# A change to a kernel

A Trainium2 kernel in raw Bass. Each change is traced through the code before it is run; then its result is given, and at the end why.

## The inputs

From the reference program:

~~~python
kernel_name = 'mk_adj_preln_d1_adj_256_1eaeac'
_drawn_inputs = setup_inputs
def setup_inputs(seed: int = 0):
    np.random.seed(seed)
    _w = jnp.asarray
    def _rec_inputs():
        import jax
        import jax.numpy as jnp
        _gk = jax.random.key(seed)
        x = -0.0005207 + 1.001 * jax.random.normal(jax.random.fold_in(_gk, 1), (8, 2048, 256), jnp.float32)
        _w = (1.0 + jnp.arange(2048, dtype=jnp.float32)) ** -0.5
        _w = _w / _w.mean()
        _pij = jnp.clip(0.00390625 * _w[:, None] * _w[None, :], 0.0, 1.0)
        _a = jax.random.uniform(jax.random.fold_in(_gk, 2), (8, 2048, 2048)) < _pij
        adj = _a.astype(jnp.int32)
        return x, adj
    x, adj = _rec_inputs()
    def _L0_gnn_setup():
        import jax, jax.numpy as jnp
        import numpy as np
        B, N, D = (8, 1024, 256)
        H, HO = (4, 64)
        T = 5
        NEG = -1000000000.0
        EPS = 1e-06
        key = jax.random.key(seed)
        ks = jax.random.split(key, 6)
        nodes_embed = jax.random.normal(ks[0], (B, N, D), dtype=jnp.float32)
        node_adj = jax.random.randint(ks[1], (B, N, N), 0, T + 1)
        W = jax.random.normal(ks[2], (H, D, HO), dtype=jnp.float32) * (1.0 / np.sqrt(D))
        a_src = jax.random.normal(ks[3], (H, T, HO), dtype=jnp.float32) * 0.1
        a_dst = jax.random.normal(ks[4], (H, T, HO), dtype=jnp.float32) * 0.1
        bias = jnp.zeros((H, HO), dtype=jnp.float32)
        ln_gamma = jnp.ones((H, HO), dtype=jnp.float32)
        ln_beta = jnp.zeros((H, HO), dtype=jnp.float32)
        return {'nodes_embed': nodes_embed, 'node_adj': node_adj, 'W': W, 'a_src': a_src, 'a_dst': a_dst, 'bias': bias, 'ln_gamma': ln_gamma, 'ln_beta': ln_beta}
    _L0_gnn_all = _L0_gnn_setup()
    _L0_gnn_in = {k: v for k, v in _L0_gnn_all.items() if k in ('W', 'a_src', 'a_dst', 'bias', 'ln_gamma', 'ln_beta', )}
    del _L0_gnn_all
    return {
        "x": x,
        "adj": adj,
        "L0_gnn_W": _L0_gnn_in["W"],
        "L0_gnn_a_src": _L0_gnn_in["a_src"],
        "L0_gnn_a_dst": _L0_gnn_in["a_dst"],
        "L0_gnn_bias": _L0_gnn_in["bias"],
        "L0_gnn_ln_gamma": _L0_gnn_in["ln_gamma"],
        "L0_gnn_ln_beta": _L0_gnn_in["ln_beta"],
    }
def setup_inputs(seed=0):
    import zlib
    import numpy as np
    out = dict(_drawn_inputs(seed))
    spreads = {'L0_gnn_bias': (0.0, 0.1), 'L0_gnn_ln_gamma': (1.0, 0.2), 'L0_gnn_ln_beta': (0.0, 0.1)}
    factors = {}
    for name, (base, spread) in spreads.items():
        noise = np.random.default_rng([zlib.crc32(name.encode()), seed]).standard_normal(out[name].shape)
        drawn = base * np.exp(spread * noise) if base else spread * noise
        out[name] = jnp.asarray(drawn.astype(out[name].dtype))
    for name, factor in factors.items():
        out[name] = (out[name] * factor).astype(out[name].dtype)
    return out
~~~

## The kernel

This version passes the check below. Parts that the changes do not touch are left out, as marked.

~~~python
from contextlib import ExitStack
import concourse.bass as bass
from concourse import mybir
P = 128
HEADS, HEAD_DIM, TYPES = 4, 64, 5
DIM = HEADS * HEAD_DIM
KC = DIM // P
AUG = HEAD_DIM + 1
PROJ = 2 * HEADS * TYPES
SRC, DST = 0, HEADS * TYPES
GCOLS = HEADS * 4 * AUG
UNIT_TILES = 4
UNIT = UNIT_TILES * P
# ... lines 14 to 17 left out
START = 24
def done(n):
    return n + START + 1
def freed(n, depth):
    return n + START + 1 - depth
# ... lines 23 to 29 left out
AX = mybir.AxisListType
def build(nc, x, adj, W, a_src, a_dst, bias, gamma, beta, out):
    batches, nodes, _ = x.shape
    tiles = nodes // P
    all_tiles = batches * tiles
    units = all_tiles // UNIT_TILES
    batch_units = tiles // UNIT_TILES
    groups = tiles // 4
# ... lines 38 to 40 left out
    h_dram = nc.dram_tensor("h_rows", (batches * nodes, DIM), F32).ap()
    uv_dram = nc.dram_tensor("uv_rows", (batches * nodes, GCOLS), F16).ap()
    score_dram = nc.dram_tensor("score_rows", (batches * nodes, PROJ), F32).ap()
    scoreT_dram = nc.dram_tensor("score_cols", (PROJ, batches * nodes), F32).ap()
    hsum_dram = nc.dram_tensor("h_sum", (batches, 2 * HEADS * AUG), F16).ap()
    keep = ExitStack()
    with keep:
        def sb(stack, name, shape, dt):
            return stack.enter_context(nc.sbuf_tensor(name, shape, dt))
        def ps(stack, name, shape, dt):
            return stack.enter_context(nc.psum_tensor(name, shape, dt))
        def sem(stack, name):
            return stack.enter_context(nc.semaphore(name))
# ... lines 54 to 59 left out
        neg_d = sb(keep, "neg_d", [P, batches * HEADS * tiles], F32)
# ... lines 61 to 65 left out
        with ExitStack() as early:
            wx = sb(early, "wx", [P, KC, DIM + PROJ], F32)
            setup_block(nc, sb, ps, sem, W, a_src, a_dst, bias, gamma, beta, wx, ident16, ident32,
                        bias_b, gamma_b, beta_b, eps, extremes, sum_aa)
            rows_block(nc, sb, ps, sem, batches, tiles, groups, x_rows, wx, ident32, rho, neg_d,
                       eps, extremes, h_dram, uv_dram, score_dram, scoreT_dram, hsum_dram)
        edges_block(nc, sb, ps, sem, batches, tiles, units, batch_units, x_rows, adj_rows, out_rows,
# ... lines 73 to 75 left out
        general_block(nc, sb, ps, sem, batches, tiles, all_tiles, x_rows, adj_rows, out_rows, h_dram,
                      score_dram, scoreT_dram, ident32, bias_b, gamma_b, beta_b, eps, verdict)
def setup_block(nc, sb, ps, sem, W, a_src, a_dst, bias, gamma, beta, wx, ident16, ident32,
                bias_b, gamma_b, beta_b, eps, extremes, sum_aa):
    with ExitStack() as s:
        a_t = sb(s, "a_t", [P, HEADS // 2, PROJ], F32)
# ... lines 82 to 88 left out
        with nc.Block() as block:
            @block.sync
            def _(sp):
                for h in range(HEADS):
                    sp.dma_start(wx[:, :, h * HEAD_DIM:(h + 1) * HEAD_DIM],
                                 W[h].rearrange("(k p) e -> p k e", p=P)).then_inc(loaded, 16)
                sp.wait_ge(a_clear, 1)
                for first, a in ((SRC, a_src), (DST, a_dst)):
                    for h in range(HEADS):
                        row, col = (h % 2) * HEAD_DIM, first + h * TYPES
                        with nc.allow_non_contiguous_dma(reason="1280 numbers, once"):
                            sp.dma_start(a_t[row:row + HEAD_DIM, h // 2, col:col + TYPES],
# ... lines 101 to 120 left out
            def _(pe):
# ... lines 122 to 130 left out
                for k in range(KC):
                    for pair in range(HEADS // 2):
                        last = nc.tensor.matmul(v_ps[:, k, 0:PROJ], w_t[:, pair, k, :],
# ... lines 134 to 137 left out
            def _(dve):
                dve.wait_ge(transposed, 1)
                nc.vector.tensor_copy(w_t[:], w_ps[:]).then_inc(w_ready, 1)
                dve.wait_ge(projected, 1)
                nc.vector.tensor_copy(wx[:, :, DIM:DIM + PROJ], v_ps[:, :, 0:PROJ])
def rows_block(nc, sb, ps, sem, batches, tiles, groups, x_rows, wx, ident32, rho, neg_d, eps,
               extremes, h_dram, uv_dram, score_dram, scoreT_dram, hsum_dram):
# ... lines 145 to 152 stand in the diff
        score = [sb(s, f"score{q}", [P, tiles, PROJ], F32) for q in (0, 1)]
        scoreT = [sb(s, f"scoreT{q}", [PROJ, span], F32) for q in (0, 1)]
        stats = sb(s, "stats", [P, tiles, 6], F32)
        mean_var = sb(s, "mean_var", [P, tiles, 2], F32)
        deviation = sb(s, "deviation", [P, tiles], F32)
        rstd = [sb(s, f"rstd{q}", [P, tiles], F32) for q in (0, 1)]
        shift = [sb(s, f"shift{q}", [P, tiles], F32) for q in (0, 1)]
        normed = [sb(s, f"normed{i}", [P, DIM], F32) for i in range(4)]
        normed_t = [sb(s, f"normed_t{i}", [P, KC, 4 * P], F32) for i in (0, 1)]
        u_exp = sb(s, "u_exp", [P, tiles, HEADS], F32)
        v_exp = sb(s, "v_exp", [P, tiles, HEADS], F32)
        whole = [sb(s, f"whole{i}", [P, HEADS, 2 * AUG], F32) for i in range(4)]
# ... lines 165 to 171 stand in the diff
        sum_ps = ps(s, "sum_ps", [P, 512], F32)
        ones_made = sem(s, "ones_made")
        stats_done, mv_done, dev_done = sem(s, "stats_done"), sem(s, "mv_done"), sem(s, "dev_done")
        rstd_done, shift_done = sem(s, "rstd_done"), sem(s, "shift_done")
# ... lines 176 to 184 stand in the diff
        sum_stored, passed = sem(s, "sum_stored"), sem(s, "passed")
        STORES = HEADS + 2
        def lagging(b, q, slot, lag, slots):
            if slot >= lag:
                return None if isinstance(b, int) and b == batches else (b, q, slot - lag)
            return None if isinstance(b, int) and b == 0 else (b - 1, 1 - q, slot - lag + slots)
        def all_batches(engine, slots_of_batch):
            for q in (0, 1):
                slots_of_batch(q, q)
            if steps > 2:
                with engine.Fori(1, steps - 1) as i:
                    for q in (0, 1):
                        slots_of_batch(2 * i + q, q)
            if steps > 1:
                for q in (0, 1):
                    slots_of_batch(batches - 2 + q, q)
            slots_of_batch(batches, 0)
        def is_at(b, last):
            return isinstance(b, int) and b == last
        with nc.Block() as block:
            @block.gpsimd
# ... lines 206 to 212 stand in the diff
                nc.gpsimd.memset(ones[:], 1.0)
# ... lines 214 to 225 stand in the diff
                    rows = x_rows[bass.ds(b * span, span), :].rearrange("(t p) d -> p t d", p=P)
                    sp.dma_start(xt[q][:], rows).then_inc(x_loaded[q], 16)
                def store_uv(b, g):
                    sp.wait_ge(lo_done, done(tiles * b + 4 * g + 3))
                    four = uv_dram[bass.ds(b * span + g * 4 * P, 4 * P), :]
                    sp.dma_start(four.rearrange("(t p) c -> p t c", p=P),
                                 parts[g % 2][:].rearrange("p t h l e -> p t (h l e)")
                                 ).then_inc(uv_stored[g % 2], 16)
                def store_rows(b, q):
                    rows = bass.ds(b * span, span)
                    sp.wait_ge(h_copied, done(tiles * b + tiles - 1))
                    for h in range(HEADS):
                        cols = slice(h * HEAD_DIM, (h + 1) * HEAD_DIM)
                        sp.dma_start(h_dram[rows, cols].rearrange("(t p) e -> p t e", p=P),
                                     haug[q][:, :, h, 0:HEAD_DIM]).then_inc(rows_stored[q], 16)
                    sp.wait_ge(e_copied, done(tiles * b + tiles - 1))
                    sp.dma_start(score_dram[rows, :].rearrange("(t p) c -> p t c", p=P),
                                 score[q][:]).then_inc(rows_stored[q], 16)
                    wait_apart(sp, sT_copied, done(groups * b + groups - 1), passed)
                    sp.dma_start(scoreT_dram[:, rows], scoreT[q][:]).then_inc(rows_stored[q], 16)
                def store_sum(b):
                    sp.wait_ge(sum_copied, done(b))
                    sp.dma_start(hsum_dram[bass.ds(b, 1), :], hsum[:].rearrange("o l c -> o (l c)")
                                 ).then_inc(sum_stored, 16)
                def slots(b, q):
                    if not (is_at(b, batches - 1) or is_at(b, batches)):
                        sp.wait_ge(normed_done, done(tiles * b - 1))
                        load(b + 1, 1 - q)
                    if not is_at(b, 0):
                        store_uv(b - 1, 0)
                        store_rows(b - 1, 1 - q)
                        store_uv(b - 1, 1)
                        store_sum(b - 1)
                        for g in range(2, groups):
                            store_uv(b - 1, g)
                load(0, 0)
                all_batches(sp, slots)
                for q in (0, 1):
                    sp.wait_ge(rows_stored[q], 16 * (START + STORES * steps))
                    sp.wait_ge(uv_stored[q], 16 * (START + batches * groups // 2))
                sp.wait_ge(sum_stored, 16 * (START + batches))
            @block.scalar
            def _(act):
                def take_deviation(b):
                    act.wait_ge(mv_done, done(b))
                    act.wait_ge(rstd_done, freed(b, 1))
                    nc.scalar.activation(deviation[:], mean_var[:, :, 1], ACT.Sqrt,
                                         bias=eps[:, 0:1]).then_inc(dev_done, 1)
                def norm(b, q, t):
                    if t == 0:
                        act.wait_ge(shift_done, done(b))
                    act.wait_ge(transposed, freed(pairs * b + t // 2, 2))
                    nc.scalar.activation(normed[t % 4][:], xt[q][:, t, :], ACT.Relu,
                                         scale=rstd[q][:, t:t + 1], bias=shift[q][:, t:t + 1]
                                         ).then_inc(normed_done, 1)
                def copy_h(b, q, t):
                    if t == 0:
                        act.wait_ge(rows_stored[q], 16 * (b // 2 * STORES + START))
                        act.wait_ge(sum_made, freed(b, 2))
                    act.wait_ge(h_made, done(tiles * b + t))
                    nc.scalar.activation(
# ... lines 287 to 292 stand in the diff
                    for first, scale, to in (
                            (DST, 1.0, u_exp[:, t:t + 4, :]), (DST, 0.01, v_exp[:, t:t + 4, :]),
                            (SRC, 0.99, rho[:, bass.ds(b * tiles + t, 4), :])):
                        last = nc.scalar.activation(
                            to, score[q][:, t:t + 4, first:first + HEADS * TYPES:TYPES], ACT.Exp,
                            scale=scale)
                    last.then_inc(exps_done, 1)
                def split_hi(b, q, t):
                    if t % 4 == 0:
                        act.wait_ge(uv_stored[t // 4 % 2], 16 * (groups // 2 * b + t // 8 + START))
                    act.wait_ge(whole_done, done(tiles * b + t))
                    nc.scalar.activation(parts[t // 4 % 2][:, t % 4, :, 0, :],
                                         whole[t % 4][:], ACT.Copy).then_inc(hi_done, 1)
                def slots(b, q):
                    for t in range(tiles):
                        if not is_at(b, batches):
                            norm(b, q, t)
# ... lines 310 to 315 stand in the diff
                        at_hi = lagging(b, q, t, HI_LAG, tiles)
                        if at_hi:
                            split_hi(*at_hi)
                        if t == tiles - 2 and not (is_at(b, batches - 1) or is_at(b, batches)):
                            take_deviation(b + 1)
                take_deviation(0)
                all_batches(act, slots)
            @block.tensor
            def _(pe):
                def transpose_pair(b, r):
                    pe.wait_ge(normed_done, done(tiles * b + 2 * r + 1))
                    pe.wait_ge(t_copied, freed(pairs * b + r, 2))
# ... lines 328 to 333 left out
                def product(b, t):
                    pe.wait_ge(t_copied, done(pairs * b + t // 2))
                    pe.wait_ge(e_copied, freed(tiles * b + t, 4))
                    for k in range(KC):
                        last = nc.tensor.matmul(
                            h_ps[t % 4][:, 0:DIM + PROJ],
                            normed_t[t // 4 % 2][:, k, t % 4 * P:(t % 4 + 1) * P],
                            wx[:, k, :], start=k == 0, stop=k == KC - 1)
                    last.then_inc(h_made, 1)
                def scores_across(b, g):
                    pe.wait_ge(sT_copied, freed(groups * b + g, 1))
                    for k in range(KC):
                        last = nc.tensor.matmul(sT_ps[0:PROJ, :], wx[:, k, DIM:DIM + PROJ],
# ... lines 347 to 361 stand in the diff
                            transpose_pair(b, r)
                        at_h = lagging(b, q, r, PRODUCT_LAG, pairs)
                        if at_h:
                            for t in (2 * at_h[2], 2 * at_h[2] + 1):
# ... lines 366 to 375 stand in the diff
            def _(dve):
                def take_stats(b, q, t):
                    if t == 0:
                        dve.wait_ge(x_loaded[q], 16 * done(b // 2))
                    for one in range(t, t + 4):
                        last = nc.vector.bn_stats(stats[:, one, :], xt[q][:, one, :])
                    last.then_inc(stats_done, 1)
                def take_mean_var(b, t):
                    wait_apart(dve, stats_done, done(groups * b + t // 4), passed)
                    for one in range(t, t + 4):
                        last = nc.vector.bn_aggr(mean_var[:, one, :], stats[:, one, :])
                    if t == tiles - 4:
                        last.then_inc(mv_done, 1)
                def invert_deviation(b, q):
                    dve.wait_ge(dev_done, done(b))
                    dve.wait_ge(normed_done, freed(tiles * b, tiles + 1))
# ... lines 392 to 397 left out
                def copy_transposed(b, r):
                    g = r // 2
                    dve.wait_ge(transposed, done(pairs * b + r))
                    dve.wait_ge(sT_made, freed(groups * b + g, 2))
                    nc.vector.tensor_copy(normed_t[g % 2][:, :, r % 2 * 2 * P:(r % 2 + 1) * 2 * P],
                                          t_ps[r % 2][:]).then_inc(t_copied, 1)
                def copy_score(b, q, t):
                    if t == 0:
                        dve.wait_ge(rows_stored[q], 16 * (b // 2 * STORES + START))
# ... lines 407 to 416 stand in the diff
                    dve.wait_ge(lo_done, freed(tiles * b + t, 4))
                    for n, factor in ((0, u_exp), (1, v_exp)):
                        last = nc.vector.scalar_tensor_tensor(
                            out=whole[t % 4][:, :, n * AUG:(n + 1) * AUG], in0=haug[q][:, t, :, :],
# ... lines 421 to 446 stand in the diff
                            score[q][:, :, first:first + HEADS * TYPES:TYPES].rearrange("p t h -> p h t"),
# ... lines 448 to 454 stand in the diff
                    inside = not is_at(b, batches)
                    next_too = inside and not is_at(b, batches - 1)
# ... lines 457 to 481 stand in the diff
                            if r >= 3 and r - 3 < groups:
                                take_mean_var(b + 1, 4 * (r - 3))
                            if r == pairs - 1:
                                invert_deviation(b + 1, 1 - q)
                    if next_too:
                        take_shift(b + 1, 1 - q)
                for g in range(groups):
                    take_stats(0, 0, 4 * g)
                for g in range(groups):
# ... lines 491 to 493 left out
                all_batches(dve, slots)
def edges_block(nc, sb, ps, sem, batches, tiles, units, batch_units, x_rows, adj_rows, out_rows,
# ... lines 496 to 504 left out
    with ExitStack() as s:
# ... lines 506 to 510 left out
        uv = sb(s, "uv", [P, 2 * tiles, HEADS, 4 * AUG], F16)
        hsum = sb(s, "hsum_b", [P, 2 * 2 * HEADS * AUG], F16)
# ... lines 513 to 515 left out
        seg = [sb(s, f"seg{i}", [P, UNIT_TILES, 4 * AUG], F32) for i in (0, 1)]
        av = [sb(s, f"av{i}", [P, UNIT_TILES, HEADS, AUG], F32) for i in (0, 1)]
        both = sb(s, "both", [P, UNIT_TILES, 2 * AUG], F32)
        num = sb(s, "num", [P, UNIT_TILES, AUG], F32)
        rden = sb(s, "rden", [P, UNIT_TILES], F32)
        o = sb(s, "o", [P, UNIT_TILES, HEAD_DIM], F32)
        sq = sb(s, "sq", [P, UNIT_TILES, HEAD_DIM], F32)
# ... lines 523 to 545 left out
        def over(t, n=HEAD_DIM):
            return t.unsqueeze(2).to_broadcast([P, UNIT_TILES, n])
        def row_of_head(row, h):
            cols = row[:, h * HEAD_DIM:(h + 1) * HEAD_DIM]
            return cols.unsqueeze(1).to_broadcast([P, UNIT_TILES, HEAD_DIM])
        with nc.Block() as block:
            @block.gpsimd
            def _(pool):
                for one in (cast_done, a_turned, at_done, unit_ready, degree_done, lone_done, av_made,
                            av_copied, step_done, masks_done, m_made, chunk_used, m_copied, folded,
                            av_used, h_used, centred, squared, var_done, dev_done, y_based, y_done):
                    pool.sem_inc(one, START)
                for one in (*edge_loaded, *own_loaded, *s_loaded, *y_stored, uv_loaded):
                    pool.sem_inc(one, 16 * START)
                with pool.Fori(0, units // 2) as i:
                    for q in (0, 1):
                        pool.wait_ge(own_loaded[q], 16 * (2 * i + 2 + START))
                        nc.gpsimd.tensor_tensor(y[q][:], y[q][:],
                                                beta_b[:].unsqueeze(1).to_broadcast([P, UNIT_TILES, DIM]),
                                                ALU.add).then_inc(y_based, 1)
            @block.sync
            def _(sp):
# ... lines 568 to 575 left out
                def load_uv(g):
                    q, part = g // batch_units % 2, g % batch_units
                    rows = uv_dram[bass.ds(g % units * UNIT, UNIT), :]
                    to = uv[:, bass.ds(q * tiles + part * UNIT_TILES, UNIT_TILES), :, :]
                    sp.dma_start(to.rearrange("p t h c -> p t (h c)"),
                                 rows.rearrange("(t p) c -> p t c", p=P)).then_inc(uv_loaded, 16)
                    width = 2 * HEADS * AUG // batch_units
                    row = hsum_dram[bass.ds(g // batch_units % batches, 1), bass.ds(part * width, width)]
# ... lines 584 to 590 left out
                def unit(k, q, first):
                    sp.wait_ge(m_made, done(k // batch_units * tiles * UNIT_TILES - 1))
                    sp.wait_ge(uv_loaded, 16 * (2 * (k + batch_units) + START))
                    load_uv(k + batch_units)
                    sp.wait_ge(h_used, freed(HEADS * k, HEADS + 1))
                    sp.dma_start(h_own[q][:], unit_rows(h_dram, k)).then_inc(own_loaded[q], 16)
                    sp.wait_ge(y_stored[q], 16 * (k // 2 + START))
# ... lines 598 to 618 left out
                with sp.Fori(1, units // 2) as i:
# ... lines 620 to 622 left out
                for q in (0, 1):
                    sp.wait_ge(y_stored[q], 16 * (START + units // 2))
            @block.scalar
            def _(act):
                def cast(m, slot):
                    act.wait_ge(edge_loaded[slot], 16 * done(m // 2))
                    act.wait_ge(a_turned, freed(2 * m + 1, 4))
                    nc.scalar.activation(a_row[slot][:].rearrange("p t c -> p (t c)"), edge[slot][:],
                                         ACT.Copy, accum_out=degree[:, bass.ds(m, 1)]
                                         ).then_inc(cast_done, 1)
                def take_at(m, parity, it, half):
                    if it == 0 and half == 0:
                        act.wait_ge(masks_done, freed(chunks * m, chunks * HEADS + 1))
# ... lines 636 to 641 left out
                def mark_lone(n, slot):
                    act.wait_ge(degree_done, done(n))
                    act.wait_ge(av_made, freed(n, 2))
                    nc.scalar.activation(lone[slot][:], ident16[:], ACT.Relu, bias=neg_degree[slot][:]
                                         ).then_inc(lone_done, 1)
                def take_av(n, parity, it):
                    if it == 0:
                        act.wait_ge(av_used, freed(n, HEADS + 1))
                    act.wait_ge(av_made, done(n))
                    nc.scalar.activation(av[parity][:, it, :, :].rearrange("p h e -> p (h e)"),
                                         av_ps[it % 2][:, 0:HEADS * AUG], ACT.Copy
                                         ).then_inc(av_copied, 1)
                def compare(p, parity, h, c):
# ... lines 655 to 658 left out
                    act.wait_ge(masks_done, freed(chunks * p + c, chunks))
# ... lines 660 to 664 left out
                def take_products(p, h, it):
                    act.wait_ge(m_made, done(UNIT_TILES * p + it))
                    if it == 0:
                        act.wait_ge(folded, freed(p, 2))
                    src = m_ps[it][:, 0:4 * AUG].rearrange("p (l u e) -> p l u e", l=2, u=2)
                    dst = seg[h % 2][:, it, :].rearrange("p (l u e) -> p l u e", l=2, u=2)
                    nc.scalar.activation(dst[:, :, 0, :], src[:, :, 0, :], ACT.Copy,
                                         scale=rho[:, bass.ds(p // HEADS * UNIT_TILES + it, 1), h])
                    nc.scalar.activation(dst[:, :, 1, :], src[:, :, 1, :], ACT.Copy
# ... lines 674 to 677 left out
                def head_deviation(g):
                    act.wait_ge(var_done, done(g))
                    nc.scalar.activation(stat[:, 2, :], stat[:, 1, :], ACT.Sqrt, bias=eps[:, 1:2],
                                         scale=1.0 / HEAD_DIM).then_inc(dev_done, 1)
# ... lines 682 to 715 left out
                if passes > 2 * body:
                    with act.Fori(1, passes // body - 1) as r:
# ... lines 718 to 724 left out
            def _(pe):
                def transpose(m, i, half):
                    if half == 0:
                        pe.wait_ge(cast_done, done(m))
                    pe.wait_ge(at_done, freed(2 * m + half, 2))
# ... lines 730 to 733 left out
                def multiply_a(n, i, q):
                    parity, it = i // UNIT_TILES % 2, i % UNIT_TILES
                    pe.wait_ge(av_copied, freed(n, 2))
                    pe.wait_ge(at_done, done(2 * n + 1))
                    out = av_ps[it % 2][:, 0:HEADS * AUG]
                    for j in range(tiles):
                        for part in (0, 1):
                            v = slice((2 * part + 1) * AUG, (2 * part + 2) * AUG)
# ... lines 742 to 745 left out
                    for part in (0, 1):
                        first = (2 * q + part) * HEADS * AUG
                        last = nc.tensor.matmul(out, lone[it % 2][:], hsum[:, first:first + HEADS * AUG],
                                                start=False, stop=part == 1)
                    last.then_inc(av_made, 1)
                def multiply_m(p, i, it, q):
                    h = i % HEADS
                    pe.wait_ge(m_copied, freed(UNIT_TILES * p + it, UNIT_TILES))
                    for j in range(tiles):
                        if it == 0 and j % 4 == 0:
                            pe.wait_ge(masks_done, done(chunks * p + j // 4))
                        last = nc.tensor.matmul(m_ps[it][:, 0:4 * AUG],
# ... lines 758 to 766 left out
                pe.wait_ge(uv_loaded, 16 * (2 * batch_units + START))
                for n in range(AV_AHEAD):
                    multiply_a(n, n, 0)
                with pe.Fori(0, batches // 2) as r:
                    for i in range(2 * tiles):
# ... lines 772 to 779 left out
                        if (i + AV_AHEAD) % tiles == 0:
                            pe.wait_ge(uv_loaded, 16 * (2 * batch_units * (2 * r + q + 2) + START))
# ... lines 782 to 784 left out
            def _(dve):
# ... lines 786 to 790 left out
                def finish_steps(g, i):
# ... lines 792 to 795 left out
                    def fold_parts():
                        dve.wait_ge(m_copied, done(UNIT_TILES * g + UNIT_TILES - 1))
                        nc.vector.tensor_tensor(both[:], seg[h % 2][:, :, 0:2 * AUG],
                                                seg[h % 2][:, :, 2 * AUG:4 * AUG], ALU.add
                                                ).then_inc(folded, 1)
                    def add_av():
# ... lines 802 to 804 left out
                        nc.vector.tensor_tensor(num[:], both[:, :, 0:AUG], av[parity][:, :, h, :], ALU.add
                                                ).then_inc(av_used, 1)
                    def subtract_mv():
                        dve.wait_ge(av_used, done(g))
                        nc.vector.tensor_tensor(num[:], num[:], both[:, :, AUG:2 * AUG], ALU.subtract
                                                ).then_inc(fin_step, 1)
                    def invert():
                        own(1)
                        nc.vector.reciprocal(rden[:], num[:, :, HEAD_DIM]).then_inc(fin_step, 1)
                    def divide():
                        own(2)
                        nc.vector.tensor_tensor(o[:], num[:, :, 0:HEAD_DIM], over(rden[:]), ALU.mult
                                                ).then_inc(fin_step, 1)
                    def add_bias():
                        own(3)
                        nc.vector.tensor_tensor(o[:], o[:], row_of_head(bias_b, h), ALU.add
                                                ).then_inc(fin_step, 1)
                    def relu_add_h():
                        own(4)
                        if h == 0:
                            dve.wait_ge(own_loaded[parity], 16 * (2 * (g // body) + 2 + START))
                        nc.vector.scalar_tensor_tensor(
                            out=o[:], in0=o[:], scalar=0.0,
                            in1=h_own[parity][:, :, h * HEAD_DIM:(h + 1) * HEAD_DIM],
                            op0=ALU.max, op1=ALU.add).then_inc(h_used, 1)
                    def head_sum():
                        dve.wait_ge(h_used, done(g))
                        nc.vector.tensor_reduce(stat[:, 0, :], o[:], axis=AX.X, op=ALU.add
                                                ).then_inc(fin_step, 1)
                    def centre():
                        own(5)
                        nc.vector.scalar_tensor_tensor(out=o[:], in0=over(stat[:, 0, :]),
                                                       scalar=1.0 / HEAD_DIM, in1=o[:],
                                                       op0=ALU.mult, op1=ALU.subtract).then_inc(centred, 1)
                    def variance():
                        dve.wait_ge(squared, done(g))
                        nc.vector.tensor_reduce(stat[:, 1, :], sq[:], axis=AX.X, op=ALU.add
# ... lines 842 to 854 left out
                    def add_to_y():
                        own(8)
                        cols = y[parity][:, :, h * HEAD_DIM:(h + 1) * HEAD_DIM]
                        if h == 0:
                            dve.wait_ge(y_based, done(g // HEADS))
                        nc.vector.tensor_tensor(cols, cols, o[:], ALU.add).then_inc(y_done, 1)
# ... lines 861 to 863 left out
                def turn(p, i, finish):
# ... lines 865 to 868 left out
                    if h == 0:
                        dve.wait_ge(at_done, done(2 * (UNIT_TILES * k + UNIT_TILES - 1) + 1))
                        nc.vector.tensor_tensor(sum_aa[:], sum_aa[:], squares[parity][:], ALU.add)
# ... lines 872 to 874 left out
                    for c in range(chunks):
                        if c < chunks - 1:
                            dve.wait_ge(chunk_used, freed((chunks - 1) * p + c, 2 * (chunks - 1)))
                        else:
                            dve.wait_ge(m_made, freed(UNIT_TILES * p + UNIT_TILES - 1, 2 * UNIT_TILES))
                        if c in by_act:
# ... lines 881 to 885 left out
                            for one in next(at_step) + next(at_step):
                                one()
# ... lines 888 to 890 left out
                        for j in range(4 * c, 4 * c + 4):
                            last = nc.vector.scalar_tensor_tensor(
# ... lines 893 to 897 left out
                            for one in next(at_step):
                                one()
                def negate_degree(n, slot):
                    dve.wait_ge(cast_done, done(n))
                    dve.wait_ge(lone_done, freed(n, 2))
# ... lines 903 to 910 left out
                with dve.Fori(1, passes // body) as r:
                    for i in range(body):
                        turn(r * body + i, i, True)
                for g in (passes - 2, passes - 1):
                    for steps in finish_steps(g, g % body):
                        for one in steps:
                            one()
def verdict_block(nc, sb, ps, sem, all_tiles, extremes, degree, sum_aa, verdict):
    with ExitStack() as s:
# ... lines 920 to 925 left out
        with nc.Block() as block:
            @block.vector
            def _(dve):
                nc.vector.tensor_reduce(sums[:, 0:1], degree[:, 0:all_tiles], axis=AX.X, op=ALU.add)
                nc.vector.tensor_reduce(sums[:, 1:2], sum_aa[:], axis=AX.X, op=ALU.add).then_inc(summed, 1)
# ... lines 931 to 939 left out
                nc.vector.tensor_reduce(all_good[:], good[:], axis=AX.XY, op=ALU.min).then_inc(step, 1)
# ... lines 941 to 943 left out
            def _(pool):
# ... lines 945 to 948 left out
                nc.gpsimd.partition_all_reduce(total[:], sums[:], P, bass.bass_isa.ReduceOp.add
                                               ).then_inc(reduced, 1)
def general_block(nc, sb, ps, sem, batches, tiles, all_tiles, x_rows, adj_rows, out_rows, h_dram,
                  score_dram, scoreT_dram, ident32, bias_b, gamma_b, beta_b, eps, verdict):
    span = tiles * P
    with ExitStack() as s:
# ... lines 955 to 959 left out
        h_head = sb(s, "g_h_head", [P, tiles, HEAD_DIM], F32)
        source = sb(s, "g_source", [P, PROJ], F32)
# ... lines 962 to 980 left out
        def over_head(t):
            return t.unsqueeze(2).to_broadcast([P, HEADS, HEAD_DIM])
        with nc.Block() as block:
            @block.sync
            def _(sp):
                wrong = sp.value_load(verdict[0:1, 0:1], min_val=0, max_val=1)
                with sp.If(wrong > 0):
                    for one in (head_done, product_done):
                        sp.sem_inc(one, 1)
                    sp.sem_inc(y_stored, 16)
                    with sp.Fori(0, all_tiles) as n:
                        rows = bass.ds(n * P, P)
                        b = n // tiles
                        sp.wait_ge(y_stored, 16 * n + 16)
                        for to, row in ((edge, adj_rows), (source, score_dram), (h_own, h_dram),
                                        (x_own, x_rows)):
                            sp.dma_start(to[:], row[rows, :]).then_inc(own_loaded, 16)
                        for h in range(HEADS):
# ... lines 999 to 1004 left out
                            sp.dma_start(h_head[:],
                                         h_dram[bass.ds(b * span, span), h * HEAD_DIM:(h + 1) * HEAD_DIM]
                                         .rearrange("(t p) e -> p t e", p=P)).then_inc(head_loaded, 16)
                        sp.wait_ge(y_done, n + 1)
                        sp.dma_start(out_rows[rows, :], o[:]).then_inc(y_stored, 16)
# ... lines 1010 to 1012 left out
            def _(act):
                wrong = act.value_load(verdict[0:1, 0:1], min_val=0, max_val=1)
                with act.If(wrong > 0):
                    with act.Fori(0, all_tiles) as n:
                        for h in range(HEADS):
# ... lines 1018 to 1021 left out
                            for quarter in range(tiles // 4):
                                cols = slice(4 * quarter, 4 * quarter + 4)
                                last = nc.scalar.activation(probs_t[:, cols, :], t_ps[:, cols, :], ACT.Copy)
                            last.then_inc(turned_copied, 1)
                        act.wait_ge(var_done, n + 1)
                        nc.scalar.activation(hstat[:, 2, :], hstat[:, 1, :], ACT.Sqrt, bias=eps[:, 1:2],
                                             scale=1.0 / HEAD_DIM).then_inc(dev_done, 1)
                act.nop()
            @block.tensor
            def _(pe):
                wrong = pe.value_load(verdict[0:1, 0:1], min_val=0, max_val=1)
                with pe.If(wrong > 0):
                    with pe.Fori(0, all_tiles) as n:
                        for h in range(HEADS):
# ... lines 1036 to 1043 left out
                            for j in range(tiles):
                                last = nc.tensor.matmul(o_ps[:, 0:HEAD_DIM], probs_t[:, j, :],
# ... lines 1046 to 1050 left out
            def _(dve):
# ... lines 1052 to 1054 left out
                with dve.If(wrong > 0):
                    with dve.Fori(0, all_tiles) as n:
# ... lines 1057 to 1062 left out
                        for h in range(HEADS):
                            dve.wait_ge(head_loaded, 16 * HEAD * (HEADS * n + h + 1))
                            for t in range(TYPES):
# ... lines 1066 to 1069 left out
                                link(nc.vector.scalar_tensor_tensor(
                                    out=to[:] if t == 0 else to, in0=target[:, t, :],
                                    scalar=source[:, col:col + 1], in1=match[:], op0=ALU.add, op1=ALU.mult))
                                if t:
                                    link(nc.vector.tensor_tensor(weight[:], weight[:], target[:, t, :],
                                                                 ALU.add))
# ... lines 1076 to 1078 left out
                            link(nc.vector.scalar_tensor_tensor(out=weight[:], in0=match[:],
                                                                scalar=NO_EDGE, in1=weight[:],
                                                                op0=ALU.mult, op1=ALU.add))
                            nc.vector.tensor_reduce(neg_max[:], weight[:], axis=AX.X, op=ALU.max,
# ... lines 1083 to 1085 left out
                            nc.vector.tensor_scalar(o[:, h * HEAD_DIM:(h + 1) * HEAD_DIM],
                                                    o_ps[:, 0:HEAD_DIM], inv_sum[:], None, ALU.mult
# ... lines 1088 to 1105 left out
                        nc.vector.tensor_tensor(o[:], o[:], x_own[:], ALU.add).then_inc(y_done, 1)
# ... lines 1107 to 1126 left out
~~~

## The check

Each version is built for the chip and then run in the instruction-level simulator with its race detector on. The run must end, and the outputs must be finite and agree with the reference within bounds. A version can fail by a data race, a semaphore race, a deadlock, NaN or inf, wrong values, a read of memory that it has not written, or a refusal by the build. The simulator fills memory that was never written with NaN and refuses most reads of bytes that still belong to an earlier tile. The race detector takes semaphore waits and drains, with what follows from them, as order. Queue order serves between TensorE's matmuls and transposes, except in the row-tile case below; on another engine it does not order a compute instruction's write after an earlier compute instruction's read, whatever the distance. It also counts as data races, when nothing orders them, two engines on one PSUM bank and 32-partition quadrant, reads included; two matmuls from different row tiles of one tiling mode into one bank and quadrant; and two Pool instructions in which different Q7 cores both read or both write the same 16 partitions, the cores being counted from each operand's start partition. A wait on an engine's compute instruction covers its earlier compute instructions. Most reads of SBUF or PSUM bytes last written under another tensor's name are refused, padding included.

## Change 1, to the kernel above

~~~diff
--- before.py
+++ after.py
@@ -145,8 +145,8 @@
     pairs = tiles // 2
     steps = batches // 2
     span = tiles * P
-    COPY_LAG, EXP_LAG, HI_LAG = 4, 9, 12
-    PRODUCT_LAG, SCORE_LAG, ACROSS_LAG, SUM_LAG, UV_LAG = 1, 2, 3, 3, 5
+    COPY_LAG, ACROSS_LAG, EXP_LAG, HI_LAG = 4, 7, 9, 12
+    PRODUCT_LAG, SCORE_LAG, SUM_LAG, UV_LAG = 1, 2, 3, 5
     with ExitStack() as s:
         xt = [sb(s, f"xt{q}", [P, tiles, DIM], F32) for q in (0, 1)]
         haug = [sb(s, f"haug{q}", [P, tiles, HEADS, AUG], F32) for q in (0, 1)]
@@ -165,7 +165,9 @@
         parts = [sb(s, f"parts{i}", [P, 4, HEADS, 2, 2 * AUG], F16) for i in (0, 1)]
         ones = sb(s, "ones", [P, 1], F32)
         hsum = sb(s, "hsum", [1, 2, HEADS * AUG], F16)
+        tile_sum = [sb(s, f"tile_sum{q}", [P, HEADS * AUG], F32) for q in (0, 1)]
         batch_max = sb(s, "batch_max", [P, 3, HEADS], F32)
+        pair_max = sb(s, "pair_max", [P, pairs, HEADS], F32)
         t_ps = [ps(s, f"t_ps{i}", [P, KC, 2 * P], F32) for i in (0, 1)]
         h_ps = [ps(s, f"h_ps{i}", [P, 512], F32) for i in range(4)]
         sT_ps = ps(s, "sT_ps", [P, 4 * P], F32)
@@ -176,9 +178,11 @@
         normed_done, transposed = sem(s, "normed_done"), sem(s, "transposed")
         t_copied, h_made, h_copied = sem(s, "t_copied"), sem(s, "h_made"), sem(s, "h_copied")
         e_copied, sT_made, sT_copied = sem(s, "e_copied"), sem(s, "sT_made"), sem(s, "sT_copied")
-        sum_made, sum_copied = sem(s, "sum_made"), sem(s, "sum_copied")
+        tiles_added, sum_made, sum_copied = (sem(s, "tiles_added"), sem(s, "sum_made"),
+                                             sem(s, "sum_copied"))
         exps_done, whole_done = sem(s, "exps_done"), sem(s, "whole_done")
         hi_done, lo_done, max_done = sem(s, "hi_done"), sem(s, "lo_done"), sem(s, "max_done")
+        pair_max_done = sem(s, "pair_max_done")
         x_loaded = [sem(s, f"x_loaded{q}") for q in (0, 1)]
         rows_stored = [sem(s, f"rows_stored{q}") for q in (0, 1)]
         uv_stored = [sem(s, f"uv_stored{i}") for i in (0, 1)]
@@ -206,7 +210,8 @@
             def _(pool):
                 for one in (stats_done, mv_done, dev_done, rstd_done, shift_done, normed_done,
                             transposed, t_copied, h_made, h_copied, e_copied, sT_made, sT_copied,
-                            sum_made, sum_copied, exps_done, whole_done, hi_done, lo_done, max_done):
+                            tiles_added, sum_made, sum_copied, exps_done, whole_done, hi_done, lo_done, max_done,
+                            pair_max_done):
                     pool.sem_inc(one, START)
                 for one in (*x_loaded, *rows_stored, *uv_stored, sum_stored):
                     pool.sem_inc(one, 16 * START)
@@ -214,12 +219,31 @@
                 for q in (0, 1):
                     last = nc.gpsimd.memset(haug[q][:, :, :, HEAD_DIM:AUG], 1.0)
                 last.then_inc(ones_made, 1)
-                with pool.Fori(0, batches) as b:
+                def split_lo(b, q, t):
+                    pool.wait_ge(hi_done, done(tiles * b + t))
+                    nc.gpsimd.tensor_tensor(parts[t // 4 % 2][:, t % 4, :, 1, :], whole[t % 4][:],
+                                            parts[t // 4 % 2][:, t % 4, :, 0, :],
+                                            ALU.subtract).then_inc(lo_done, 1)
+                def add_tile(b, q, t):
+                    rows = haug[q][:].rearrange("p t h e -> p t (h e)")
+                    pool.wait_ge(h_copied, done(tiles * b + t))
+                    if t == 0:
+                        return
+                    if t == 1:
+                        pool.wait_ge(sum_made, freed(b, 2))
+                    else:
+                        pool.wait_ge(tiles_added, done((tiles - 1) * b + t - 2))
+                    nc.gpsimd.tensor_tensor(tile_sum[q][:], rows[:, 0, :] if t == 1 else tile_sum[q][:],
+                                            rows[:, t, :], ALU.add).then_inc(tiles_added, 1)
+                def slots(b, q):
                     for t in range(tiles):
-                        pool.wait_ge(hi_done, done(tiles * b + t))
-                        nc.gpsimd.tensor_tensor(parts[t // 4 % 2][:, t % 4, :, 1, :], whole[t % 4][:],
-                                                parts[t // 4 % 2][:, t % 4, :, 0, :],
-                                                ALU.subtract).then_inc(lo_done, 1)
+                        at_sum = lagging(b, q, t, COPY_LAG, tiles)
+                        if at_sum:
+                            add_tile(*at_sum)
+                        at_lo = lagging(b, q, t, HI_LAG, tiles)
+                        if at_lo:
+                            split_lo(*at_lo)
+                all_batches(pool, slots)
             @block.sync
             def _(sp):
                 def load(b, q):
@@ -287,6 +311,12 @@
                         haug[q][:, t, :, 0:HEAD_DIM],
                         h_ps[t % 4][:, 0:DIM].rearrange("p (h e) -> p h e", h=HEADS),
                         ACT.Copy).then_inc(h_copied, 1)
+                def copy_across(b, q, g):
+                    if g == 0:
+                        act.wait_ge(rows_stored[q], 16 * (b // 2 * STORES + START))
+                    act.wait_ge(sT_made, done(groups * b + g))
+                    nc.scalar.activation(scoreT[q][:, g * 4 * P:(g + 1) * 4 * P], sT_ps[0:PROJ, :],
+                                         ACT.Copy).then_inc(sT_copied, 1)
                 def exponentials(b, q, t):
                     act.wait_ge(e_copied, done(tiles * b + t + 3))
                     act.wait_ge(whole_done, freed(tiles * b + t + 3, tiles))
@@ -310,6 +340,9 @@
                         at_h = lagging(b, q, t, COPY_LAG, tiles)
                         if at_h:
                             copy_h(*at_h)
+                        at_across = lagging(b, q, t, ACROSS_LAG, tiles)
+                        if at_across and at_across[2] % 4 == 0:
+                            copy_across(at_across[0], at_across[1], at_across[2] // 4)
                         at_exp = lagging(b, q, t, EXP_LAG, tiles)
                         if at_exp and at_exp[2] % 4 == 0:
                             exponentials(*at_exp)
@@ -347,15 +380,11 @@
                                                 normed_t[g % 2][:, k, :], start=k == 0,
                                                 stop=k == KC - 1)
                     last.then_inc(sT_made, 1)
-                def add_to_sum(b, q, t):
-                    pe.wait_ge(h_copied, done(tiles * b + t))
-                    if t == 0:
-                        pe.wait_ge(sum_copied, freed(b, 1))
-                    one = nc.tensor.matmul(sum_ps[0:1, 0:HEADS * AUG], ones[:],
-                                           haug[q][:, t, :, :].rearrange("p h e -> p (h e)"),
-                                           start=t == 0, stop=t == tiles - 1)
-                    if t == tiles - 1:
-                        one.then_inc(sum_made, 1)
+                def add_rows(b, q):
+                    pe.wait_ge(tiles_added, done((tiles - 1) * b + tiles - 2))
+                    pe.wait_ge(sum_copied, freed(b, 1))
+                    nc.tensor.matmul(sum_ps[0:1, 0:HEADS * AUG], ones[:], tile_sum[q][:], start=True,
+                                     stop=True).then_inc(sum_made, 1)
                 def slots(b, q):
                     for r in range(pairs):
                         if not is_at(b, batches):
@@ -366,10 +395,8 @@
                                 product(at_h[0], t)
                             if at_h[2] % 2 == 1:
                                 scores_across(at_h[0], at_h[2] // 2)
-                        at_sum = lagging(b, q, r, SUM_LAG, pairs)
-                        if at_sum:
-                            for t in (2 * at_sum[2], 2 * at_sum[2] + 1):
-                                add_to_sum(at_sum[0], at_sum[1], t)
+                        if r == SUM_LAG and not is_at(b, 0):
+                            add_rows(b - 1, 1 - q)
                 pe.wait_ge(ones_made, 1)
                 all_batches(pe, slots)
             @block.vector
@@ -407,10 +434,6 @@
                     dve.wait_ge(h_copied, done(tiles * b + t))
                     nc.vector.tensor_copy(score[q][:, t, :], h_ps[t % 4][:, DIM:DIM + PROJ]
                                           ).then_inc(e_copied, 1)
-                def copy_across(b, q, g):
-                    dve.wait_ge(sT_made, done(groups * b + g))
-                    nc.vector.tensor_copy(scoreT[q][:, g * 4 * P:(g + 1) * 4 * P], sT_ps[0:PROJ, :]
-                                          ).then_inc(sT_copied, 1)
                 def make_uv(b, q, t):
                     if t % 4 == 0:
                         dve.wait_ge(exps_done, done(groups * b + t // 4))
@@ -421,26 +444,33 @@
                             scalar=SCALE, in1=factor[:, t, :].unsqueeze(2).to_broadcast([P, HEADS, AUG]),
                             op0=ALU.mult, op1=ALU.mult)
                     last.then_inc(whole_done, 1)
+                def take_pair_max(b, q, r):
+                    dve.wait_ge(h_copied, done(tiles * b + 2 * r + 1))
+                    if r == 0:
+                        dve.wait_ge(max_done, done(3 * b - 1))
+                    nc.vector.tensor_reduce(
+                        pair_max[:, r, :],
+                        haug[q][:, 2 * r:2 * r + 2, :, 0:HEAD_DIM].rearrange("p t h e -> p h t e"),
+                        axis=AX.XY, op=ALU.max, apply_absolute_value=True).then_inc(pair_max_done, 1)
                 def take_sum(b):
                     dve.wait_ge(sum_made, done(b))
                     dve.wait_ge(sum_stored, 16 * (b + START))
                     nc.vector.tensor_copy(hsum[:, 0, :], sum_ps[0:1, 0:HEADS * AUG]).then_inc(max_done, 1)
                 def take_sum_lo(b):
-                    dve.wait_ge(max_done, done(3 * b))
+                    dve.wait_ge(max_done, done(3 * b + 1))
                     nc.vector.tensor_tensor(hsum[:, 1, :], sum_ps[0:1, 0:HEADS * AUG], hsum[:, 0, :],
                                             ALU.subtract).then_inc(sum_copied, 1)
                 def take_batch_max(b, q):
                     dve.wait_ge(e_copied, done(tiles * b + tiles - 1))
                     dve.wait_ge(max_done, done(3 * b - 1))
-                    dve.wait_ge(h_copied, done(tiles * b + tiles - 1))
+                    dve.wait_ge(pair_max_done, done(pairs * b + pairs - 1))
                     nc.vector.tensor_scalar(
                         neg_d[:, bass.ds(b * (HEADS * tiles), HEADS * tiles)].rearrange(
                             "p (h t) -> p h t", h=HEADS),
                         score[q][:, :, DST:DST + HEADS * TYPES:TYPES].rearrange("p t h -> p h t"),
                         -1.0, None, ALU.mult)
                     nc.vector.tensor_reduce(
-                        batch_max[:, 0, :], haug[q][:, :, :, 0:HEAD_DIM].rearrange("p t h e -> p h t e"),
-                        axis=AX.XY, op=ALU.max, apply_absolute_value=True)
+                        batch_max[:, 0, :], pair_max[:].rearrange("p r h -> p h r"), axis=AX.X, op=ALU.max)
                     for n, first in ((1, DST), (2, SRC)):
                         last = nc.vector.tensor_reduce(
                             batch_max[:, n, :],
@@ -448,7 +478,7 @@
                             axis=AX.X, op=ALU.max, apply_absolute_value=True)
                     last.then_inc(max_done, 1)
                 def take_extremes(b):
-                    dve.wait_ge(max_done, done(3 * b + 1))
+                    dve.wait_ge(max_done, done(3 * b))
                     nc.vector.tensor_tensor(extremes[:], extremes[:], batch_max[:], ALU.max
                                             ).then_inc(max_done, 1)
                 def slots(b, q):
@@ -457,25 +487,24 @@
                     for r in range(pairs):
                         if inside:
                             copy_transposed(b, r)
+                        if r == SUM_LAG + 1 and not is_at(b, 0):
+                            take_sum(b - 1)
                         at_score = lagging(b, q, r, SCORE_LAG, pairs)
                         if at_score:
                             for t in (2 * at_score[2], 2 * at_score[2] + 1):
                                 copy_score(at_score[0], at_score[1], t)
-                        at_across = lagging(b, q, r, ACROSS_LAG, pairs)
-                        if at_across and at_across[2] % 2 == 0:
-                            copy_across(at_across[0], at_across[1], at_across[2] // 2)
-                        if r == SUM_LAG - 1 and not is_at(b, 0):
-                            take_sum(b - 1)
+                        at_max = lagging(b, q, r, SUM_LAG, pairs)
+                        if at_max:
+                            take_pair_max(*at_max)
                         at_uv = lagging(b, q, r, UV_LAG, pairs)
                         if at_uv:
                             for t in (2 * at_uv[2], 2 * at_uv[2] + 1):
                                 make_uv(at_uv[0], at_uv[1], t)
-                        if r == SUM_LAG - 1 and not is_at(b, 0):
-                            take_sum_lo(b - 1)
                         if r == SUM_LAG and not is_at(b, 0):
                             take_batch_max(b - 1, 1 - q)
                         if r == SUM_LAG + 1 and not is_at(b, 0):
                             take_extremes(b - 1)
+                            take_sum_lo(b - 1)
                         if next_too:
                             if r >= 2 and r - 2 < groups:
                                 take_stats(b + 1, 1 - q, 4 * (r - 2))
~~~

### Trace

1. The hunks, in order, with tiles = 16, pairs = 8, groups = 4, batches = 8, steps = 4:
   - Lags: `ACROSS_LAG` goes from 3 pair slots to 7 tile slots; `SUM_LAG` stays 3 pair slots.
   - Buffers: `tile_sum[0..1]` [128, 260] F32 and `pair_max` [128, 8, 4] F32, both SBUF.
   - Semaphores: `tiles_added` and `pair_max_done`, both added to the START list.
   - Pool: `split_lo` moves to slots at HI_LAG; `add_tile` is new and touches `haug` and `tile_sum`.
   - ScalarE: `copy_across` arrives, from `sT_ps` to `scoreT`.
   - TensorE: `add_to_sum` (16 matmuls) becomes one `add_rows` on `sum_ps`.
   - VectorE: `copy_across` leaves, `take_pair_max` is new, and `take_batch_max` reads `pair_max`.
   - `max_done` indices in `take_sum_lo` and `take_extremes`, and the slot order in `slots`, change.

2. Space and operands. Growth is 2 × 1040 + 128 bytes per partition, which is small. `add_tile` has only SBUF operands on Pool, so the Trainium skill's rule that GpSimd cannot touch PSUM is kept. `copy_across` reads PSUM on ScalarE and writes SBUF, which is allowed. The matmul output is 260 fp32 columns, within one bank. All are legal.

3. Pool chain. For batch 0, t = 0 only waits on `h_copied`. At t = 1, `sum_made` must reach freed(0, 2) = 23, and START gives 24. That add reads rows 0 and 1 and writes `tile_sum[0]`, taking `tiles_added` to 25. At t = 2 the wait is done(0) = 25, met by t = 1; at t = 15 it is done(13) = 38, met by t = 14. Each batch makes 15 increments, matching `(tiles - 1) * b`. The ones column read with `rows` was written by the memset on Pool: `ones_made` holds TensorE, whose products lead to ScalarE's `h_copied`, on which Pool waits. The read is ordered.

4. Reuse of `tile_sum[q]` and `haug[q]`. For b = 2, t = 1 waits for `sum_made` at freed(2, 2) = 25, the matmul of batch 0, which read `tile_sum[0]`. `copy_h` at t = 0 has the same wait, and that matmul waited on all 15 adds of batch 0, so Pool's reads of `haug[0]` are finished too. VectorE's `haug` reads of batch 0 precede its later `copy_score` increments, which TensorE's `pe.wait_ge(e_copied, freed(tiles * b + t, 4))` covers before `h_made`. This closes.

5. Scores across on ScalarE. `copy_across` for group g runs at tile slot 4g + 7: slots 7, 11, 15, then slot 3 of the next batch. Is `sT_made` reachable by then? `scores_across(g)` stands in TensorE slot 2g + 2, whose transpose needs `normed_done` of tile 4g + 5, issued by ScalarE at slot 4g + 5. Its products up to tile 4g + 3 need `e_copied` of tile 4g - 1, which needs `copy_h` at ScalarE slot 4g + 3. Both come before 4g + 7. `sT_copied` is indexed as before, and the new `rows_stored[q]` wait is the one `copy_h` uses. No cycle arises here.

6. New numbering of `max_done`. In the slots of batch b, work for b - 1 runs as follows: `take_batch_max` at r = 3, `take_sum` at r = 4 near the top, `take_extremes` at r = 4 near the end. For batch index n these are increments 3n, 3n + 1 and 3n + 2. `take_sum_lo` waits done(3n + 1) and `take_extremes` waits done(3n), both consistent. The wait in `take_batch_max`, done(3n - 1), is the previous batch's `take_extremes`. These agree.

7. The other new waiter on `max_done` is in `take_pair_max`:
   `if r == 0: dve.wait_ge(max_done, done(3 * b - 1))`.
   Does the increment it wants come earlier in VectorE's own stream? The call is `at_max = lagging(b, q, r, SUM_LAG, pairs)`. With slot 3 and lag 3, `lagging` returns (b, q, 0), so the wait stands at r = 3 of batch b itself. The increment 3b - 1 is `take_extremes(b - 1)`, which stands at `r == SUM_LAG + 1`, that is r = 4 of the same batch.

8. First trips by hand. In batch 0, r = 3: the wait is done(-1) = 24, met by START. Pair maxima 0 to 4 are taken at r = 3 to 7; all `max_done` work is skipped by `not is_at(b, 0)`, so `max_done` is 24. In batch 1, r = 0 to 2: pair maxima 5, 6 and 7 of batch 0 are taken. At r = 3, `take_pair_max(1, 1, 0)` waits for `max_done` >= done(2) = 27. In program order `take_batch_max(0)` follows that call in the same slot, and `take_sum(0)` and `take_extremes(0)` follow at r = 4. The value is still 24.

9. Can another source lift `max_done` from 24 to 27? Its printed increments are START from Pool and the three on VectorE, all behind the wait. The Trainium skill states that VectorE's queue is strict FIFO, so later instructions cannot pass a blocked one. The helper bodies left out near `invert_deviation` belong to deviation and shift work, and the consistent counts of step 6 leave no room for further `max_done` increments. VectorE therefore blocks permanently.

10. Consequence elsewhere. TensorE still issues `add_rows(0)`, since it needs only Pool's sums and `sum_copied` at freed(0, 1) = 24. That cannot release VectorE. `t_copied`, `e_copied` and `sum_copied` stop advancing, and TensorE, ScalarE, Pool and the SP stores halt behind them.

11. Could a race come sooner? In batch 0, `pair_max` has one writer and no reader. `sum_ps` is first read by `take_sum(0)`, beyond the block. `sT_ps` alternates through `sT_made` and `sT_copied`, and `tile_sum` is ordered by step 3. No earlier unordered pair is visible.

12. Weighing. The Pool sum, the move of `copy_across` and the `max_done` renumbering close. The wait in `take_pair_max` for batch 1 requires an increment that VectorE itself issues one pair slot later, on every schedule. The forecast is a deadlock in `rows_block` at batch 1, pair slot 3.

Verdict before the run: it deadlocks (chance of passing: 3 in 100).

### Result

The version deadlocked.

~~~text
DeadlockException: Deadlock detected!
simulate(): machine quiescent with 10 timeline(s) still parked — deadlock:
  Core 0: DVE waits for an instruction of its own.
  The program has branches, so an instruction said to be still to come may never run.
  Core 0: DVE is stuck at I-3359 (TensorReduce, kernel.py:451): max_done (Sem129) is 24 and must be >= 27. DVE I-3373 (TensorReduce, kernel.py:475) would add 1, but comes 10 instructions after this wait, on the same engine; 17 more instructions would add to it.
  Core 0: SP is stuck at I-810 (DMACopy, kernel.py:272): sum_copied (Sem124) is 24 and must be >= 25. DVE I-3405 (TensorTensor, kernel.py:461) would add 1, but comes 32 instructions after I-3359, where DVE is stuck; 5 more instructions would add to it.
  Core 0: ACT is stuck at I-1258 (Activation, kernel.py:334): whole_done (Sem126) is 36 and must be >= 37. DVE I-3363 (TensorScalarPtr, kernel.py:442) would add 1, but comes 3 instructions after I-3359, where DVE is stuck; 83 more instructions would add to it.
  Core 0: PE is stuck at I-2368 (EventSemaphore, just before kernel.py:363): normed_done (Sem114) is 49 and must be >= 50. ACT I-1260 (Activation, kernel.py:
~~~

## Trying a fix

Steps 7 to 9 found this fault: at batch 1 `take_pair_max` waits for `max_done` 27 while DVE stands at 24. A repair can run `take_batch_max(b - 1)` first and await only that increment, 25; lowering the wait alone to 25 would still deadlock, and dropping it would overwrite unread maxima.

~~~diff
--- before.py
+++ after.py
@@ -448,5 +448,5 @@
                     dve.wait_ge(h_copied, done(tiles * b + 2 * r + 1))
                     if r == 0:
-                        dve.wait_ge(max_done, done(3 * b - 1))
+                        dve.wait_ge(max_done, done(3 * (b - 1)))
                     nc.vector.tensor_reduce(
                         pair_max[:, r, :],
@@ -494,4 +494,6 @@
                             for t in (2 * at_score[2], 2 * at_score[2] + 1):
                                 copy_score(at_score[0], at_score[1], t)
+                        if r == SUM_LAG and not is_at(b, 0):
+                            take_batch_max(b - 1, 1 - q)
                         at_max = lagging(b, q, r, SUM_LAG, pairs)
                         if at_max:
@@ -501,6 +503,4 @@
                             for t in (2 * at_uv[2], 2 * at_uv[2] + 1):
                                 make_uv(at_uv[0], at_uv[1], t)
-                        if r == SUM_LAG and not is_at(b, 0):
-                            take_batch_max(b - 1, 1 - q)
                         if r == SUM_LAG + 1 and not is_at(b, 0):
                             take_extremes(b - 1)
~~~

At r = 3 `take_batch_max(b - 1)` now reads all eight maxima, the last taken at r = 2, before `take_pair_max(b, q, 0)` overwrites one. Its increment is index 3 * (b - 1), exactly what the new wait asks; batch 0 asks 22 and has 24. The order and numbering of the three `max_done` increments stay. The remaining risk is a fault in the moved sums or `copy_across` that the deadlock hid; their recounted waits close, so passing is likely. Chance of passing: 87 in 100.

The patched version passed the check.

The pass confirms that the patch cures the fault within the simulator's check; the patched version was not run on a chip. It adds no order beyond what the refill of `pair_max` needs and keeps the whole change: only the place of `take_batch_max` within slot r = 3 moves. The move and the new count were not tested apart. The hidden fault that the forecast allowed for did not show.

## Why change 1 failed

A wait can be met only by increments that do not stand behind it in the same engine's queue; this follows from the code's order and from the strict FIFO that the Trainium skill gives for VectorE. Before the change there was no `pair_max` to refill: `take_batch_max` reduced `haug` directly, so no such wait was needed. A chip would hang as well (not run).

The trace in hindsight. Steps 7 and 8 decided it, and they hold. Step 10 is off in a detail: it has ScalarE and TensorE halt behind `t_copied`, `e_copied` and `sum_copied`, while the message stops ScalarE on `whole_done`, which VectorE's `make_uv` raises, and TensorE on ScalarE's `normed_done`. Its claim that TensorE issues `add_rows(0)` is borne out: the awaited 50 is done(25), pair 4 of batch 1, which TensorE reaches after its slot r = 3. Step 9 leaned partly on left-out lines near `invert_deviation`; the message's count of 24 bears the inference out up to the block. The patched version settles for the checker the doubts over the Pool sum and the moved `copy_across`, which it keeps unchanged.

To carry over. When a reduction is split into per-slot parts with a buffer reused each batch, and the buffer's reader runs on the engine that refills it, place that reader, and the increment that the reuse wait needs, ahead of that wait in the engine's program order, and check this for the second batch as well as the first.
